# Repeated constant-ready waits on the Pool and Vector engines replaced by pass-marker semaphore increments

A Trainium2 kernel in raw Bass, reviewed for correctness before it was run.

## The reference

~~~python
import numpy as np
import jax
import jax.numpy as jnp
def _softmax(x, axis=-1):
    return jax.nn.softmax(x, axis=axis)
def _gelu(x):
    return jax.nn.gelu(x, approximate=True)
def _silu(x):
    return jax.nn.silu(x)
def _sigmoid(x):
    return jax.nn.sigmoid(x)
def _layernorm(x, axis=-1, eps=1e-05):
    m = jnp.mean(x, axis=axis, keepdims=True)
    v = jnp.var(x, axis=axis, keepdims=True)
    return (x - m) / jnp.sqrt(v + eps)
def _scatter_add(tgt, idx, src, axis=0):
    return tgt.at[idx].add(src)
def _segment_sum(src, seg, n):
    return jax.ops.segment_sum(src, seg, n)
kernel_name = 'mk_flamingo_gated_d1_seqx_r8_ada65b'
def setup_inputs(seed: int=0):
    np.random.seed(seed)
    _w = jnp.asarray
    def _rec_inputs():
        import jax
        import jax.numpy as jnp
        _rk = jax.random.key(seed)
        x = -0.0005207 + 1.001 * jax.random.normal(jax.random.fold_in(_rk, 1), (8, 128, 512), jnp.float32)
        _lenS = 128 - jax.random.randint(jax.random.fold_in(_rk, 7), (8,), 0, max(1, 128 // 4) + 1, jnp.int32)
        _lenS2 = 128 - jax.random.randint(jax.random.fold_in(_rk, 8), (8,), 0, max(1, 128 // 4) + 1, jnp.int32)
        _ctx_4096P = jax.random.normal(jax.random.fold_in(_rk, 11), (8, 16, 512), jnp.float32)
        _ctx_4096c = jax.random.dirichlet(jax.random.fold_in(_rk, 511), 0.3 * jnp.ones((16,), jnp.float32), (8, 128))
        _ctx_4096t = jnp.einsum('bsk,bkd->bsd', _ctx_4096c, _ctx_4096P)
        _ctx_4096t = _ctx_4096t * jax.lax.rsqrt(jnp.mean(jnp.square(_ctx_4096t)) + 1e-12) * 0.953939
        ctx_4096 = -0.00010331 + 0.999899 * (_ctx_4096t + 0.3 * jax.random.normal(jax.random.fold_in(_rk, 611), (8, 128, 512), jnp.float32))
        _g = jax.random.normal(jax.random.fold_in(_rk, 9001), (2, 1), jnp.float32)
        _g = jnp.sign(_g) * jnp.maximum(jnp.abs(_g), 1.0) + (_g == 0) * 1.0
        g_xattn = _g[0]
        g_ffn = _g[1]
        return (x, ctx_4096, g_xattn, g_ffn)
    x, ctx_4096, g_xattn, g_ffn = _rec_inputs()
    def _L0_xattn_setup():
        import jax, jax.numpy as jnp
        import numpy as np
        B, Q, D = (8, 64, 512)
        CTX = 512
        H, KV, HD = (16, 4, 96)
        G = H // KV
        key = jax.random.key(seed)
        ks = jax.random.split(key, 6)
        s = 0.02
        return {'latents': jax.random.normal(ks[0], (B, Q, D), jnp.float32), 'context': jax.random.normal(ks[1], (B, CTX, D), jnp.float32), 'Wq': jax.random.normal(ks[2], (H * HD, D), jnp.float32) * s, 'Wk': jax.random.normal(ks[3], (KV * HD, D), jnp.float32) * s, 'Wv': jax.random.normal(ks[4], (KV * HD, D), jnp.float32) * s, 'Wo': jax.random.normal(ks[5], (D, H * HD), jnp.float32) * s}
    _L0_xattn_all = _L0_xattn_setup()
    _L0_xattn_in = {k: v for k, v in _L0_xattn_all.items() if k in ('Wq', 'Wk', 'Wv', 'Wo')}
    del _L0_xattn_all
    def _L0_ffn_setup():
        import jax, jax.numpy as jnp
        import numpy as np
        HID = 512
        INTER = 1376
        BITS = 4
        PACK = 8
        MAXQ = 15
        GROUP = 128
        def _dequant(qweight, scales, qzeros, g_idx):
            shifts = jnp.arange(PACK, dtype=jnp.uint32) * BITS
            qw = qweight.astype(jnp.uint32)
            w = (qw[:, None, :] >> shifts[None, :, None] & MAXQ).reshape(-1, qweight.shape[1])
            qz = qzeros.astype(jnp.uint32)
            z = ((qz[:, :, None] >> shifts[None, None, :] & MAXQ) + 1).reshape(qzeros.shape[0], -1)
            s = scales[g_idx]
            return (w.astype(scales.dtype) - z[g_idx].astype(scales.dtype)) * s
        key = jax.random.key(seed)
        ks = jax.random.split(key, 16)
        def qw(k, K, N):
            return jax.random.randint(k, (K // PACK, N), 0, 2147483647, dtype=jnp.int32)
        def qz(k, G, N):
            return jax.random.randint(k, (G, N // PACK), 0, 2147483647, dtype=jnp.int32)
        def sc(k, G, N):
            return jax.random.uniform(k, (G, N), jnp.float32, 0.001, 0.01)
        Gk = HID // GROUP
        Gd = INTER // GROUP
        return {'x': jax.random.normal(ks[0], (4, 256, HID), jnp.float32), 'gate_qweight': qw(ks[1], HID, INTER), 'gate_scales': sc(ks[2], Gk, INTER), 'gate_qzeros': qz(ks[3], Gk, INTER), 'gate_g_idx': (jnp.arange(HID) // GROUP).astype(jnp.int32), 'up_qweight': qw(ks[4], HID, INTER), 'up_scales': sc(ks[5], Gk, INTER), 'up_qzeros': qz(ks[6], Gk, INTER), 'up_g_idx': (jnp.arange(HID) // GROUP).astype(jnp.int32), 'down_qweight': qw(ks[7], INTER, HID), 'down_scales': sc(ks[8], Gd, HID), 'down_qzeros': qz(ks[9], Gd, HID), 'down_g_idx': (jnp.arange(INTER) // GROUP).astype(jnp.int32)}
    _L0_ffn_all = _L0_ffn_setup()
    _L0_ffn_in = {k: v for k, v in _L0_ffn_all.items() if k in ('gate_qweight', 'gate_scales', 'gate_qzeros', 'gate_g_idx', 'up_qweight', 'up_scales', 'up_qzeros', 'up_g_idx', 'down_qweight', 'down_scales', 'down_qzeros', 'down_g_idx')}
    del _L0_ffn_all
    return {'x': x, 'ctx_4096': ctx_4096, 'g_xattn': g_xattn, 'g_ffn': g_ffn, 'L0_xattn_Wq': _L0_xattn_in['Wq'], 'L0_xattn_Wk': _L0_xattn_in['Wk'], 'L0_xattn_Wv': _L0_xattn_in['Wv'], 'L0_xattn_Wo': _L0_xattn_in['Wo'], 'L0_ffn_gate_qweight': _L0_ffn_in['gate_qweight'], 'L0_ffn_gate_scales': _L0_ffn_in['gate_scales'], 'L0_ffn_gate_qzeros': _L0_ffn_in['gate_qzeros'], 'L0_ffn_gate_g_idx': _L0_ffn_in['gate_g_idx'], 'L0_ffn_up_qweight': _L0_ffn_in['up_qweight'], 'L0_ffn_up_scales': _L0_ffn_in['up_scales'], 'L0_ffn_up_qzeros': _L0_ffn_in['up_qzeros'], 'L0_ffn_up_g_idx': _L0_ffn_in['up_g_idx'], 'L0_ffn_down_qweight': _L0_ffn_in['down_qweight'], 'L0_ffn_down_scales': _L0_ffn_in['down_scales'], 'L0_ffn_down_qzeros': _L0_ffn_in['down_qzeros'], 'L0_ffn_down_g_idx': _L0_ffn_in['down_g_idx']}
def reference(x, ctx_4096, g_xattn, g_ffn, L0_xattn_Wq, L0_xattn_Wk, L0_xattn_Wv, L0_xattn_Wo, L0_ffn_gate_qweight, L0_ffn_gate_scales, L0_ffn_gate_qzeros, L0_ffn_gate_g_idx, L0_ffn_up_qweight, L0_ffn_up_scales, L0_ffn_up_qzeros, L0_ffn_up_g_idx, L0_ffn_down_qweight, L0_ffn_down_scales, L0_ffn_down_qzeros, L0_ffn_down_g_idx):
    import jax
    import jax.numpy as jnp
    def _L0_xattn_ref(latents, context, Wq, Wk, Wv, Wo):
        import jax, jax.numpy as jnp
        import numpy as np
        B, Q, D = (8, 64, 512)
        CTX = 512
        H, KV, HD = (16, 4, 96)
        G = H // KV
        b, q_len, _ = latents.shape
        hidden = jnp.concatenate([context, latents], axis=1)
        s_len = hidden.shape[1]
        q = (latents @ Wq.T).reshape(b, q_len, H, HD)
        k = (hidden @ Wk.T).reshape(b, s_len, KV, HD)
        v = (hidden @ Wv.T).reshape(b, s_len, KV, HD)
        q = q.transpose(0, 2, 1, 3).reshape(b, KV, G, q_len, HD)
        k = k.transpose(0, 2, 1, 3)
        v = v.transpose(0, 2, 1, 3)
        scale = 1.0 / jnp.sqrt(jnp.asarray(HD, q.dtype))
        scores = jnp.einsum('bkgqd,bksd->bkgqs', q, k) * scale
        attn = jax.nn.softmax(scores.astype(jnp.float32), axis=-1).astype(q.dtype)
        out = jnp.einsum('bkgqs,bksd->bkgqd', attn, v)
        out = out.reshape(b, H, q_len, HD).transpose(0, 2, 1, 3).reshape(b, q_len, H * HD)
        return out @ Wo.T
    def _L0_ffn_ref(x, gate_qweight, gate_scales, gate_qzeros, gate_g_idx, up_qweight, up_scales, up_qzeros, up_g_idx, down_qweight, down_scales, down_qzeros, down_g_idx):
        import jax, jax.numpy as jnp
        import numpy as np
        HID = 512
        INTER = 1376
        BITS = 4
        PACK = 8
        MAXQ = 15
        GROUP = 128
        def _dequant(qweight, scales, qzeros, g_idx):
            shifts = jnp.arange(PACK, dtype=jnp.uint32) * BITS
            qw = qweight.astype(jnp.uint32)
            w = (qw[:, None, :] >> shifts[None, :, None] & MAXQ).reshape(-1, qweight.shape[1])
            qz = qzeros.astype(jnp.uint32)
            z = ((qz[:, :, None] >> shifts[None, None, :] & MAXQ) + 1).reshape(qzeros.shape[0], -1)
            s = scales[g_idx]
            return (w.astype(scales.dtype) - z[g_idx].astype(scales.dtype)) * s
        Wg = _dequant(gate_qweight, gate_scales, gate_qzeros, gate_g_idx)
        Wu = _dequant(up_qweight, up_scales, up_qzeros, up_g_idx)
        Wd = _dequant(down_qweight, down_scales, down_qzeros, down_g_idx)
        xf = x.reshape(-1, x.shape[-1])
        h = jax.nn.silu(xf @ Wg) * (xf @ Wu)
        out = h @ Wd
        return out.reshape(x.shape[:-1] + (Wd.shape[1],))
    x = x + jnp.tanh(g_xattn[0]) * _L0_xattn_ref(_layernorm(x, axis=-1), ctx_4096, L0_xattn_Wq, L0_xattn_Wk, L0_xattn_Wv, L0_xattn_Wo)
    x = x + jnp.tanh(g_ffn[0]) * _L0_ffn_ref(_layernorm(x, axis=-1), L0_ffn_gate_qweight, L0_ffn_gate_scales, L0_ffn_gate_qzeros, L0_ffn_gate_g_idx, L0_ffn_up_qweight, L0_ffn_up_scales, L0_ffn_up_qzeros, L0_ffn_up_g_idx, L0_ffn_down_qweight, L0_ffn_down_scales, L0_ffn_down_qzeros, L0_ffn_down_g_idx)
    return x
_drawn_inputs = setup_inputs
def setup_inputs(seed=0):
    import zlib
    import numpy as np
    out = dict(_drawn_inputs(seed))
    spreads = {}
    factors = {'L0_xattn_Wq': 6.951, 'L0_xattn_Wk': 7.023}
    for name, (base, spread) in spreads.items():
        noise = np.random.default_rng([zlib.crc32(name.encode()), seed]).standard_normal(out[name].shape)
        drawn = base * np.exp(spread * noise) if base else spread * noise
        out[name] = jnp.asarray(drawn.astype(out[name].dtype))
    for name, factor in factors.items():
        out[name] = (out[name] * factor).astype(out[name].dtype)
    return out
~~~

## The kernel before

This version passed the check below.

Parts that the change does not touch are left out, as marked.

~~~python
from contextlib import ExitStack
import concourse.bass as bass
from concourse import mybir
F32 = mybir.dt.float32
F32R = mybir.dt.float32r
I32 = mybir.dt.int32
ALU = mybir.AluOpType
ACT = mybir.ActivationFunctionType
AX = mybir.AxisListType
P = 128
BATCH, TOK, D = 8, 128, 512
HEADS, KV, HD = 16, 4, 96
GROUP = HEADS // KV
DC = D // P
PAIRS = BATCH // 2
QT = 3
TAIL = 32
INTER = 1376
NT = (INTER + P - 1) // P
LAST_N = INTER - (NT - 1) * P
SCALE = float(HD) ** -0.5
EPS = 1e-5
HIGH, LOW = 0, 1
PASSES = ((HIGH, HIGH), (HIGH, LOW), (LOW, HIGH))
PACK = 8
ZB = 2
NB = INTER // ZB
GATE_GROUPS, DOWN_GROUPS = D // P, INTER // P
SPREAD = {0: ("Q2.0", "Q2.1"), 1: ("Q2.2",), 2: ("Q3.0", "Q3.1"), 3: ("Q3.2",), 4: ("H0", "H1"), 5: ("H2", "H3")}
UNITS = 2 * KV
# ... lines 31 to 35 left out
PRO_SPLIT = 2 * QT + HEADS * HD // P + DC
PRO_JOBS = PRO_SPLIT + HEADS * HD // P
PAIR_JOBS = len(ring_jobs(False))
PAIR_SPLIT = PAIR_JOBS - UNITS
# ... lines 40 to 53 left out
    out = [("gate", 0, i, P), ("gate", 1, i, P), ("up", 0, i, P), ("up", 1, i, P)]
    for k in range(3):
        if last and 3 * i + k >= NT:
            continue
        rows = LAST_N if last and 3 * i + k == NT - 1 else P
        out.append(("down", 0, i * 3 + k, rows))
    return out
BLOCKS_PER_PAIR = 7
def build(nc, x, ctx, g_xattn, g_ffn, Wq, Wk, Wv, Wo, gate, up, down, out):
    quant = {"gate": gate, "up": up, "down": down}
    with ExitStack() as top:
        def sem(name):
            return top.enter_context(nc.semaphore(name))
        def sbuf(stack, name, shape, dt=F32):
            return stack.enter_context(nc.sbuf_tensor(name, shape, dt))
        x1_scratch = nc.dram_tensor("x1_scratch", (BATCH, TOK, D), F32, kind="Internal").ap()
        wgu_scratch = nc.dram_tensor("wgu_scratch", (2, DC, P, INTER), F32, kind="Internal").ap()
        wd_scratch = nc.dram_tensor("wd_scratch", (NT * P, D), F32, kind="Internal").ap()
        ps_scores = top.enter_context(nc.psum_tensor("ps_scores", [P, 2, GROUP * 256], F32))
        ps_pt = top.enter_context(nc.psum_tensor("ps_pt", [P, 2, 512], F32))
        ps_ring = top.enter_context(nc.psum_tensor("ps_ring", [P, 2, 512], F32))
        ident = sbuf(top, "ident", [P, P])
        gates = sbuf(top, "gates", [P, 2])
        tgate = sbuf(top, "tgate", [P, 2])
        neg_half = sbuf(top, "neg_half", [P, 4])
        bn = sbuf(top, "bn", [P, 4, 6])
        mv = sbuf(top, "mv", [P, 4, 2])
        veps = sbuf(top, "veps", [P, 4])
        rstd = sbuf(top, "rstd", [P, 4])
        att = ExitStack()
        wqT = sbuf(att, "wqT", [P, 2, DC, HEADS * HD], F32R)
        wkT = sbuf(att, "wkT", [P, 2, DC, KV * HD], F32R)
        wvT = sbuf(att, "wvT", [P, 2, DC, KV * HD], F32R)
        hT = sbuf(att, "hT", [P, 2, DC, 4, P], F32R)
        woT = sbuf(att, "woT", [P, KV * QT, D])
        oT = sbuf(att, "oT", [P, KV * QT, 2 * TOK])
        xin = sbuf(att, "xin", [P, 4, D])
        xres = sbuf(att, "xres", [P, 2, D])
        negmax = sbuf(att, "negmax", [P, 2, GROUP])
        sums = sbuf(att, "sums", [P, 2, GROUP])
        rsums = sbuf(att, "rsums", [P, 2, GROUP])
        gidx_i = sbuf(att, "gidx_i", [P, 2 * DC + NT], I32)
        gidx = sbuf(att, "gidx", [P, 2 * DC + NT])
        gneg = sbuf(att, "gneg", [P, 2 * DC + NT])
        idx = sbuf(att, "idx", [P, 1], I32)
        shift_row = sbuf(att, "shift_row", [P, 1], I32)
        shift_col = sbuf(att, "shift_col", [P, PACK], I32)
        rowno = sbuf(att, "rowno", [P, 1], I32)
        dq_q = sbuf(att, "dq_q", [P, NB], I32)
        dq_z = sbuf(att, "dq_z", [P, NB], I32)
        dq_zraw = sbuf(att, "dq_zraw", [P, NB // PACK], I32)
        dq_s = sbuf(att, "dq_s", [P, NB])
        with ExitStack() as raw:
            wq_raw = sbuf(raw, "wq_raw", [P, KV * QT, D])
            wk_raw = sbuf(raw, "wk_raw", [P, QT, D])
            wv_raw = sbuf(raw, "wv_raw", [P, QT, D])
            wo_raw = sbuf(raw, "wo_raw", [P, DC, KV * QT, P])
        qT = [sbuf(att, f"qT{n}", [P, 2, QT, 2 * TOK], F32R) for n in range(2)]
        q3T = [sbuf(att, f"q3T{n}", [P, 2, 2 * TOK], F32R) for n in range(2)]
        kT = sbuf(att, "kT", [P, 2, QT, 512], F32R)
        k3T = sbuf(att, "k3T", [P, 2, 512], F32R)
        v_sb = sbuf(att, "v_sb", [P, 2, 4, KV * HD], F32R)
        probs = sbuf(att, "probs", [P, 2, GROUP, 256])
        pT = sbuf(att, "pT", [P, 2, 2, 512], F32R)
        att.close()
        ffn = ExitStack()
        wgu = sbuf(ffn, "wgu", [P, 2, 2, DC, INTER], F32R)
        wd = sbuf(ffn, "wd", [P, 2, NT, D], F32R)
        x2T = sbuf(ffn, "x2T", [P, 2, DC, BATCH * TOK], F32R)
        hidden = sbuf(ffn, "hidden", [P, 2, 2, 512], F32R)
        silu = sbuf(ffn, "silu", [P, 2, 512])
        x1t = sbuf(ffn, "x1t", [P, 2, D])
        yt = sbuf(ffn, "yt", [P, 2, D])
        st_gu = sbuf(ffn, "st_gu", [P, 2, 2, DC, P])
        st_d = sbuf(ffn, "st_d", [P, 2, D])
        ffn.close()
        const_ready = sem("const_ready")
        shifts_ready = sem("shifts_ready")
        wk_in, wv_in, wo_in = sem("wk_in"), sem("wv_in"), sem("wo_in")
        wq_in = sem("wq_in")
        small_in = sem("small_in")
        x_in = sem("x_in")
        ln_stat = sem("ln_stat")
        ln_var = sem("ln_var")
        ln_rstd = sem("ln_rstd")
        ln_done = sem("ln_done")
        tanh_done = sem("tanh_done")
        ring_full, ring_high, ring_free = sem("ring_full"), sem("ring_high"), sem("ring_free")
        k3_in = sem("k3_in")
        q3_in = [sem("q3_in0"), sem("q3_in1")]
        s_full, maxed, expd, recip, normed = (sem(n) for n in ("s_full", "maxed", "expd", "recip", "normed"))
        pt_full, pt_high, pt_low = sem("pt_full"), sem("pt_high"), sem("pt_low")
        y_full, y_free = sem("y_full"), sem("y_free")
        xres_in, x1_out = sem("xres_in"), sem("x1_out")
        gi_chain = sem("gi_chain")
        idx_ready, gathered, q_in, unpacked, w_ready, w_out, dq_chain = (
            sem(n) for n in ("idx_ready", "gathered", "q_in", "unpacked", "w_ready", "w_out", "dq_chain"))
        stage_in = [sem("stage_in0"), sem("stage_in1")]
        w_high, w_low = sem("w_high"), sem("w_low")
        x1_in = [sem("x1_in0"), sem("x1_in1")]
        f_stat, f_mv, f_var, f_rstd, f_ln = (sem(n) for n in ("f_stat", "f_mv", "f_var", "f_rstd", "f_ln"))
        xt_full, xt_high, xt_low = sem("xt_full"), sem("xt_high"), sem("xt_low")
        g_full, u_full, silu_done, h_done, h_high, h_low, down_done = (
            sem(n) for n in ("g_full", "u_full", "silu_done", "h_done", "h_high", "h_low", "down_done"))
        f_y_full, f_y_free = sem("f_y_full"), sem("f_y_free")
        res_in = [sem("res_in0"), sem("res_in1")]
        o_out = [sem("o_out0"), sem("o_out1")]
        block = top.enter_context(nc.Block())
        def in_rows(src, i):
            return src[bass.ds(i * 2, 2)].rearrange("b p d -> p b d")
        @block.sync
        def _(sp):
            sp.dma_start(xin[:, 0:2, :], in_rows(x, 0)).then_inc(x_in, 16)
            sp.dma_start(xin[:, 2:4, :], in_rows(ctx, 0)).then_inc(x_in, 16)
            sp.dma_start(wk_raw[0:HD], Wk[0:QT * HD].rearrange("(j p) d -> p j d", p=HD)).then_inc(wk_in, 16)
            sp.dma_start(wk_raw[HD:P], Wk[QT * HD:].rearrange("(j p) d -> p j d", p=TAIL)).then_inc(wk_in, 16)
            sp.dma_start(wv_raw[:], Wv.rearrange("(j p) d -> p j d", p=P)).then_inc(wv_in, 16)
            for kv in range(KV):
                rows, dst = Wq[kv * GROUP * HD:(kv + 1) * GROUP * HD], wq_raw[:, kv * QT:(kv + 1) * QT]
                sp.dma_start(dst[0:HD], rows[0:QT * HD].rearrange("(j p) d -> p j d", p=HD)).then_inc(wq_in, 16)
                sp.dma_start(dst[HD:P], rows[QT * HD:].rearrange("(j p) d -> p j d", p=TAIL)).then_inc(wq_in, 16)
            for b in range(DC):
                cols = Wo[b * P:(b + 1) * P].rearrange("p (k c) -> p k c", k=KV)
                dst = wo_raw[:, b].rearrange("p (k j) e -> p k j e", k=KV)
                for kv in range(KV):
                    sp.dma_start(dst[:, kv, :, 0:HD], cols[:, kv, 0:QT * HD].rearrange("p (j e) -> p j e", j=QT)).then_inc(wo_in, 16)
                    sp.dma_start(dst[:, kv, :, HD:P], cols[:, kv, QT * HD:].rearrange("p (j e) -> p j e", j=QT)).then_inc(wo_in, 16)
            def raw_block(i, last, k):
                name, cb, t, rows = dequant_blocks(i, last)[k]
                qw = quant[name][0]
                width, cols = (NB, INTER) if name != "down" else (D, D)
                first = i * BLOCKS_PER_PAIR + k
                if k > 0 or last:
                    sp.wait_ge(w_out, first * 16)
                src = bass.AP(qw.tensor, t * (P // PACK * cols) + cb * NB, [[cols, rows // PACK], [0, PACK], [1, width]])
                sp.dma_start(dq_q[0:rows, 0:width], src).then_inc(q_in, 16)
            def store_block(i, last, k):
                name, cb, t, rows = dequant_blocks(i, last)[k]
                sp.wait_ge(w_ready, i * BLOCKS_PER_PAIR + (k + 1))
                if name == "down":
                    dst = wd_scratch[bass.ds(t * P, rows)]
                    sp.dma_start(dst, dq_q[0:rows, 0:D].bitcast(F32)).then_inc(w_out, 16)
                else:
                    dst = wgu_scratch[("gate", "up").index(name)].rearrange("c p n -> (c p) n")
                    sp.dma_start(dst[bass.ds(t * P, P), cb * NB:(cb + 1) * NB], dq_q[:].bitcast(F32)).then_inc(w_out, 16)
            def body(i, last):
                ring = Ring(i, last)
                blocks = len(dequant_blocks(i, last))
                if not last:
                    sp.wait_ge(ring_full, i * PAIR_JOBS + PRO_JOBS)
                    sp.dma_start(xin[:, 0:2, :], in_rows(x, i + 1)).then_inc(x_in, 16)
                    sp.dma_start(xin[:, 2:4, :], in_rows(ctx, i + 1)).then_inc(x_in, 16)
                def tails(dst, src, done, width):
                    for j in range(QT):
                        sp.dma_start(dst[TAIL * j:TAIL * (j + 1), :, 0:width].bitcast(F32), src[HD:P, :, j, 0:width].bitcast(F32)).then_inc(done, 16)
                sp.wait_ge(ring_free, ring.done("K2"))
                tails(k3T, kT, k3_in, 512)
                sp.wait_ge(ring_free, ring.done("Q0.2"))
                tails(q3T[0], qT[0], q3_in[0], 2 * TOK)
                sp.wait_ge(ring_free, ring.done("Q1.2"))
                tails(q3T[1], qT[1], q3_in[1], 2 * TOK)
                raw_block(i, last, 0)
                for u in range(UNITS):
                    if u in (1, 3):
                        kv = (u + 3) // 2
                        sp.wait_ge(ring_free, ring.done(f"Q{kv}.2"))
                        tails(q3T[kv % 2], qT[kv % 2], q3_in[kv % 2], 2 * TOK)
                    if u == 4:
                        sp.wait_ge(x1_out, i * 32)
                        sp.dma_start(xres[:], in_rows(x, i)).then_inc(xres_in, 16)
                    if 1 <= u <= blocks:
                        store_block(i, last, u - 1)
                        if u < blocks:
                            raw_block(i, last, u)
                for b in range(2):
                    sp.wait_ge(y_free, i * 2 + (b + 1))
                    sp.dma_start(x1_scratch[bass.ds(i * 2 + b, 1)].rearrange("b p d -> (b p) d"), xres[:, b]).then_inc(x1_out, 16)
            with sp.Fori(0, PAIRS - 1, 1) as i:
                body(i, False)
            body(PAIRS - 1, True)
            sp.wait_ge(x1_out, PAIRS * 32)
            sp.wait_ge(w_out, 16 * (BLOCKS_PER_PAIR * PAIRS - 1))
            def load_x1(m):
                if m >= 2:
                    sp.wait_ge(xt_full, m - 1)
                sp.dma_start(x1t[:, m % 2], x1_scratch[m]).then_inc(x1_in[m % 2], 16)
            def load_w(n):
                w = P if n < NT - 1 else LAST_N
                if n >= 2:
                    sp.wait_ge(w_low, n - 1)
                for m in range(2):
                    src = wgu_scratch[m, :, :, n * P:n * P + w].rearrange("c p n -> p c n")
                    sp.dma_start(st_gu[:, n % 2, m, :, 0:w], src).then_inc(stage_in[n % 2], 16)
                sp.dma_start(st_d[0:w, n % 2], wd_scratch[n * P:n * P + w]).then_inc(stage_in[n % 2], 16)
            load_x1(0)
            load_x1(1)
            load_w(0)
            load_w(1)
            for m in range(2, BATCH):
                load_x1(m)
            for n in range(2, NT):
                load_w(n)
            for m in range(BATCH):
                if m < 2:
                    sp.wait_ge(f_ln, BATCH)
                    sp.wait_ge(xt_full, BATCH)
                else:
                    sp.wait_ge(f_y_free, m - 1)
                    sp.wait_ge(o_out[m % 2], 16 * (m // 2))
                sp.dma_start(x1t[:, m % 2], x1_scratch[m]).then_inc(res_in[m % 2], 16)
                sp.wait_ge(f_y_free, m + 1)
                sp.dma_start(out[m], yt[:, m % 2]).then_inc(o_out[m % 2], 16)
            for n in range(2):
                sp.wait_ge(o_out[n], 16 * (BATCH // 2))
        @block.gpsimd
        def _(pool):
            nc.gpsimd.memset(ident[:], 0.0).then_inc(const_ready, 1)
            pool.wait_ge(const_ready, 1)
            nc.gpsimd.affine_select(out=ident[:], in_=ident[:], compare_op=ALU.not_equal, fill=1.0, base=0,
                                    pattern=[[-1, P]], channel_multiplier=1).then_inc(const_ready, 1)
            nc.gpsimd.memset(neg_half[:], -0.5).then_inc(const_ready, 1)
            nc.gpsimd.iota(rowno[:], pattern=[[0, 1]], base=0, channel_multiplier=1).then_inc(const_ready, 1)
            nc.gpsimd.iota(shift_col[:], pattern=[[4, PACK]], base=0, channel_multiplier=0).then_inc(const_ready, 1)
            def ln_power(n):
                pool.wait_ge(ln_var, n)
                nc.gpsimd.tensor_tensor(out=rstd[:, 0:2], in0=veps[:, 0:2], in1=neg_half[:, 0:2], op=ALU.pow).then_inc(ln_rstd, 1)
            def normalise(i, u):
                pool.wait_ge(const_ready, 3)
                pool.wait_ge(recip, i * UNITS + (u + 1))
                for h in range(GROUP):
                    op = nc.gpsimd.tensor_scalar(probs[:, u % 2, h], probs[:, u % 2, h], rsums[:, u % 2, h:h + 1], 1.0,
                                                 ALU.mult, ALU.mult)
                op.then_inc(normed, 1)
            def gather(i, last, k):
                name, cb, t, rows = dequant_blocks(i, last)[k]
                _, scales, zeros, _ = quant[name]
                width, split = (NB, ZB) if name != "down" else (D, 1)
                pool.wait_ge(idx_ready, i * BLOCKS_PER_PAIR + (k + 1))
                if k > 0 or last:
                    pool.wait_ge(w_ready, i * BLOCKS_PER_PAIR + k)
                pool.wait_ge(const_ready, 3)
                at = bass.IndirectOffsetOnAxis(ap=idx[0:rows, 0:1], axis=0)
                nc.gpsimd.indirect_dma_start(dq_s[0:rows, 0:width], None, scales.rearrange("g (b n) -> (g b) n", b=split), at).then_inc(gathered, 16)
                nc.gpsimd.indirect_dma_start(dq_zraw[0:rows, 0:width // PACK], None, zeros.rearrange("g (b n) -> (g b) n", b=split), at).then_inc(gathered, 16)
            def rescale(i, last, k):
                name, cb, t, rows = dequant_blocks(i, last)[k]
                width = NB if name != "down" else D
                pool.wait_ge(unpacked, i * BLOCKS_PER_PAIR + (k + 1))
                w = dq_q[0:rows, 0:width].bitcast(F32)
                nc.gpsimd.tensor_tensor(out=w, in0=w, in1=dq_s[0:rows, 0:width], op=ALU.mult).then_inc(w_ready, 1)
            pool.wait_ge(const_ready, 3)
            ln_power(1)
            def body(i, last):
                blocks = len(dequant_blocks(i, last))
                normalise(i, 0)
                normalise(i, 1)
                for u in range(UNITS):
                    if u < blocks:
                        gather(i, last, u)
                    if u == 1 and not last:
                        ln_power(i + 2)
                    if u + 2 < UNITS:
                        normalise(i, u + 2)
                    if u < blocks:
                        rescale(i, last, u)
            with pool.Fori(0, PAIRS - 1, 1) as i:
                body(i, False)
            body(PAIRS - 1, True)
            for m in range(BATCH):
                pool.wait_ge(f_var, m + 1)
                nc.gpsimd.tensor_tensor(out=rstd[:, m % 2:m % 2 + 1], in0=veps[:, m % 2:m % 2 + 1],
                                        in1=neg_half[:, 0:1], op=ALU.pow).then_inc(f_rstd, 1)
        @block.scalar
        def _(act):
            act.dma_start(gates[:, 0:1], bass.AP(g_xattn.tensor, 0, [[0, P], [1, 1]])).then_inc(small_in, 16)
            act.dma_start(gates[:, 1:2], bass.AP(g_ffn.tensor, 0, [[0, P], [1, 1]])).then_inc(small_in, 16)
            act.wait_ge(gi_chain, 1)
            act.dma_start(gidx_i[:, 0:DC], gate[3].rearrange("(c p) -> p c", p=P), allow_slow_non_contiguous=True).then_inc(small_in, 16)
            act.dma_start(gidx_i[:, DC:2 * DC], up[3].rearrange("(c p) -> p c", p=P), allow_slow_non_contiguous=True).then_inc(small_in, 16)
            act.dma_start(gidx_i[:, 2 * DC:2 * DC + NT - 1],
                           down[3][0:(NT - 1) * P].rearrange("(c p) -> p c", p=P), allow_slow_non_contiguous=True).then_inc(small_in, 16)
            act.dma_start(gidx_i[0:LAST_N, 2 * DC + NT - 1:], down[3][(NT - 1) * P:].rearrange("(c p) -> p c", c=1), allow_slow_non_contiguous=True).then_inc(small_in, 16)
            act.wait_ge(small_in, 96)
            nc.scalar.activation(tgate[:], gates[:], ACT.Tanh).then_inc(tanh_done, 1)
            def high(job_done, bank, dst, cols=512, rows=P, shape=None, scale=1.0):
                act.wait_ge(ring_full, job_done)
                src = ps_ring[0:rows, bank, 0:cols]
                if shape:
                    src = src.rearrange(*shape[0], **shape[1])
                nc.scalar.activation(dst, src, ACT.Copy, scale=scale).then_inc(ring_high, 1)
            by_chunk = (("p (c n) -> p c n",), {"c": DC})
            for job in range(2 * QT + HEADS * HD // P):
                dst, t = (wkT, job) if job < QT else (wvT, job - QT) if job < 2 * QT else (wqT, job - 2 * QT)
                high(job + 1, job % 2, dst[:, HIGH, :, t * P:(t + 1) * P], shape=by_chunk)
            for m in range(DC):
                job = PRO_JOBS - DC + m
                high(job + 1, job % 2, hT[:, HIGH, :, m, :], shape=by_chunk)
            def body(i, last):
                ring = Ring(i, last)
                def evacuate(job):
                    done, bank = ring.done(job), ring.bank(job)
                    if job[0] == "K":
                        dst = kT[:, HIGH, int(job[1])].rearrange("p (b t s) -> p t b s", b=2, t=2)
                        high(done, bank, dst, shape=(("p (t b s) -> p t b s",), {"b": 2, "t": 2}))
                    elif job[0] == "V":
                        high(done, bank, v_sb[:, HIGH, int(job[1])], KV * HD)
                    elif job[0] == "Q":
                        high(done, bank, qT[int(job[1]) % 2][:, HIGH, int(job[3])], 2 * TOK, scale=SCALE)
                    else:
                        high(done, bank, hT[:, HIGH, :, int(job[1]), :], shape=by_chunk)
                def exponentials(u):
                    act.wait_ge(maxed, i * UNITS + (u + 1))
                    for h in range(GROUP):
                        op = nc.scalar.activation(probs[:, u % 2, h], ps_scores[:, u % 2, h * 256:(h + 1) * 256], ACT.Exp,
                                                  bias=negmax[:, u % 2, h:h + 1], accum_out=sums[:, u % 2, h:h + 1])
                    op.then_inc(expd, 1)
                for job in ("K0", "K1", "K2", "Q0.0", "Q0.1", "Q0.2"):
                    evacuate(job)
                exponentials(0)
                evacuate("V0")
                evacuate("V1")
                exponentials(1)
                for job in ("V2", "V3", "Q1.0", "Q1.1", "Q1.2"):
                    evacuate(job)
                for u in range(UNITS):
                    for t in range(2):
                        act.wait_ge(pt_full, i * (2 * UNITS) + (2 * u + t + 1))
                        nc.scalar.activation(pT[:, HIGH, t], ps_pt[:, t], ACT.Copy).then_inc(pt_high, 1)
                    if u + 2 < UNITS:
                        exponentials(u + 2)
                    for job in SPREAD.get(u, ()):
                        if not (last and job[0] == "H"):
                            evacuate(job)
            with act.Fori(0, PAIRS - 1, 1) as i:
                body(i, False)
            body(PAIRS - 1, True)
            act.wait_ge(y_full, 2 * PAIRS)
            act.wait_ge(y_free, 2 * PAIRS)
            def split_w(n):
                w = P if n < NT - 1 else LAST_N
                act.wait_ge(stage_in[n % 2], 48 * (n // 2 + 1))
                for m in range(2):
                    nc.scalar.activation(wgu[:, HIGH, m, :, n * P:n * P + w], st_gu[:, n % 2, m, :, 0:w], ACT.Copy)
                nc.scalar.activation(wd[0:w, HIGH, n], st_d[0:w, n % 2], ACT.Copy).then_inc(w_high, 1)
            split_w(0)
            for m in range(BATCH):
                act.wait_ge(xt_full, m + 1)
                bank = ps_pt[:, m % 4] if m % 4 < 2 else ps_ring[:, m % 4 - 2]
                nc.scalar.activation(x2T[:, HIGH, :, m * P:(m + 1) * P], bank.rearrange("p (c n) -> p c n", c=DC),
                                     ACT.Copy).then_inc(xt_high, 1)
            split_w(1)
            for hf in range(2):
                for n in range(NT):
                    w, at = (P if n < NT - 1 else LAST_N), hf * NT + n
                    act.wait_ge(g_full, at + 1)
                    if at >= 2:
                        act.wait_ge(h_low, at - 1)
                    nc.scalar.activation(silu[0:w, at % 2], ps_scores[0:w, at % 2, 0:512], ACT.Silu).then_inc(silu_done, 1)
                    if hf == 0 and n + 2 < NT:
                        split_w(n + 2)
                    act.wait_ge(h_done, at + 1)
                    if at >= 2:
                        act.wait_ge(down_done, at - 1)
                    nc.scalar.activation(hidden[0:w, at % 2, HIGH], silu[0:w, at % 2], ACT.Copy).then_inc(h_high, 1)
        @block.vector
        def _(dve):
            nc.vector.memset(gidx_i[:], 0).then_inc(gi_chain, 1)
            def layer_norm(i_next, wait_in):
                dve.wait_ge(x_in, wait_in)
                for m in range(2):
                    nc.vector.bn_stats(bn[:, m], xin[:, m]).then_inc(ln_stat, 1)
                base = i_next * 5
                dve.wait_ge(const_ready, 5)
                dve.wait_ge(ln_stat, base + 2)
                for m in range(2):
                    nc.vector.bn_aggr(mv[:, m], bn[:, m]).then_inc(ln_stat, 1)
                dve.wait_ge(ln_stat, base + 4)
                nc.vector.tensor_scalar(veps[:, 0:2], mv[:, 0:2, 1], EPS, None, ALU.add).then_inc(ln_var, 1)
            def layer_norm_apply(i_next):
                dve.wait_ge(ln_rstd, i_next + 1)
                for m in range(2):
                    op = nc.vector.tensor_scalar(xin[:, m], xin[:, m], mv[:, m, 0:1], rstd[:, m:m + 1], ALU.subtract, ALU.mult)
                op.then_inc(ln_done, 1)
                nc.vector.memset(bn[:, 3], 0.0).then_inc(ln_stat, 1)
            def low(high_done, bank, dst, hi, cols=512, shape=None, scale=None):
                dve.wait_ge(ring_high, high_done)
                src = ps_ring[:, bank, 0:cols]
                if shape:
                    src = src.rearrange(*shape[0], **shape[1])
                if scale is None:
                    nc.vector.tensor_tensor(dst, src, hi.bitcast(F32), ALU.subtract).then_inc(ring_free, 1)
                else:
                    nc.vector.scalar_tensor_tensor(out=dst, in0=src, scalar=scale, in1=hi.bitcast(F32), op0=ALU.mult,
                                                   op1=ALU.subtract).then_inc(ring_free, 1)
            dve.wait_ge(const_ready, 5)
            nc.vector.tensor_scalar(shift_row[:], rowno[:], PACK - 1, 2, ALU.bitwise_and, ALU.logical_shift_left).then_inc(shifts_ready, 1)
            by_chunk = (("p (c n) -> p c n",), {"c": DC})
            layer_norm(0, 32)
            for job in range(2 * QT + HEADS * HD // P):
                dst, t = (wkT, job) if job < QT else (wvT, job - QT) if job < 2 * QT else (wqT, job - 2 * QT)
                low(job + 1, job % 2, dst[:, LOW, :, t * P:(t + 1) * P], dst[:, HIGH, :, t * P:(t + 1) * P], shape=by_chunk)
                if job == 2:
                    layer_norm_apply(0)
            first = 2 * QT + HEADS * HD // P
            for t in range(KV * QT):
                job = first + t
                dve.wait_ge(ring_full, job + 1)
                nc.vector.tensor_copy(woT[:, t], ps_ring[:, job % 2]).then_inc(ring_free, 1)
            for m in range(DC):
                job = PRO_JOBS - DC + m
                low(first + m + 1, job % 2, hT[:, LOW, :, m, :], hT[:, HIGH, :, m, :], shape=by_chunk)
            dve.wait_ge(small_in, 96)
            nc.vector.tensor_copy(gidx[:], gidx_i[:]).then_inc(gi_chain, 1)
            dve.wait_ge(gi_chain, 2)
            for cols, groups in ((slice(0, 2 * DC), GATE_GROUPS), (slice(2 * DC, 2 * DC + NT), DOWN_GROUPS)):
                nc.vector.tensor_scalar(gneg[:, cols], gidx[:, cols], 0.0, float(groups), ALU.is_lt, ALU.mult).then_inc(gi_chain, 1)
            dve.wait_ge(gi_chain, 4)
            nc.vector.tensor_tensor(gidx[:], gidx[:], gneg[:], ALU.add).then_inc(gi_chain, 1)
            dve.wait_ge(gi_chain, 5)
            for cols, groups in ((slice(0, 2 * DC), GATE_GROUPS), (slice(2 * DC, 2 * DC + NT), DOWN_GROUPS)):
                nc.vector.tensor_scalar(gidx[:, cols], gidx[:, cols], 0.0, float(groups - 1), ALU.max, ALU.min).then_inc(gi_chain, 1)
            dve.wait_ge(gi_chain, 7)
            dve.wait_ge(shifts_ready, 1)
            dve.wait_ge(tanh_done, 1)
            def indices(i, last, k):
                name, cb, t, rows = dequant_blocks(i, last)[k]
                col = {"gate": 0, "up": DC, "down": 2 * DC}[name] + t
                split = ZB if name != "down" else 1
                nc.vector.tensor_scalar(idx[:], gidx[:, bass.ds(col, 1)], float(split), float(cb), ALU.mult, ALU.add).then_inc(idx_ready, 1)
            def unpack(i, last, k):
                name, cb, t, rows = dequant_blocks(i, last)[k]
                width = NB if name != "down" else D
                n = i * BLOCKS_PER_PAIR + (k + 1)
                dve.wait_ge(gathered, n * 32)
                z = dq_z[0:rows, 0:width]
                nc.vector.tensor_tensor(z.rearrange("p (c j) -> p c j", j=PACK),
                                        dq_zraw[0:rows, 0:width // PACK].unsqueeze(2).to_broadcast([rows, width // PACK, PACK]),
                                        shift_col[0:rows].unsqueeze(1).to_broadcast([rows, width // PACK, PACK]),
                                        ALU.logical_shift_right).then_inc(dq_chain, 1)
                dve.wait_ge(q_in, n * 16)
                q = dq_q[0:rows, 0:width]
                nc.vector.tensor_scalar(q, q, shift_row[0:rows, 0:1], PACK * 2 - 1, ALU.logical_shift_right,
                                        ALU.bitwise_and).then_inc(dq_chain, 1)
                dve.wait_ge(dq_chain, i * (3 * BLOCKS_PER_PAIR) + (3 * k + 1))
                nc.vector.tensor_scalar(z, z, PACK * 2 - 1, None, ALU.bitwise_and).then_inc(dq_chain, 1)
                dve.wait_ge(dq_chain, i * (3 * BLOCKS_PER_PAIR) + (3 * k + 3))
                nc.vector.scalar_tensor_tensor(out=q.bitcast(F32), in0=q, scalar=1.0, in1=z, op0=ALU.subtract,
                                               op1=ALU.subtract).then_inc(unpacked, 1)
            def body(i, last):
                ring = Ring(i, last)
                blocks = len(dequant_blocks(i, last))
                def evacuate(job):
                    done, bank = ring.high(job), ring.bank(job)
                    if job[0] == "K":
                        def dst(part):
                            return kT[:, part, int(job[1])].rearrange("p (b t s) -> p t b s", b=2, t=2)
                        low(done, bank, dst(LOW), dst(HIGH), shape=(("p (t b s) -> p t b s",), {"b": 2, "t": 2}))
                    elif job[0] == "V":
                        low(done, bank, v_sb[:, LOW, int(job[1])], v_sb[:, HIGH, int(job[1])], KV * HD)
                    elif job[0] == "Q":
                        q = qT[int(job[1]) % 2]
                        low(done, bank, q[:, LOW, int(job[3])], q[:, HIGH, int(job[3])], 2 * TOK, scale=SCALE)
                    else:
                        low(done, bank, hT[:, LOW, :, int(job[1]), :], hT[:, HIGH, :, int(job[1]), :], shape=by_chunk)
                def maxima(u):
                    dve.wait_ge(s_full, i * UNITS + (u + 1))
                    nc.vector.tensor_reduce(negmax[:, u % 2], ps_scores[:, u % 2].rearrange("p (h s) -> p h s", h=GROUP),
                                            AX.X, ALU.max, negate=True).then_inc(maxed, 1)
                def reciprocals(u):
                    dve.wait_ge(expd, i * UNITS + (u + 1))
                    nc.vector.reciprocal(rsums[:, u % 2], sums[:, u % 2]).then_inc(recip, 1)
                def attention_out(u):
                    kv, b = u // 2, u % 2
                    dve.wait_ge(ring_full, ring.done(f"O{u}"))
# ... lines 528 to 622 left out
        def _(pe):
            pe.wait_ge(const_ready, 2)
            def transpose_job(job, tiles):
                if job >= 2:
# ... lines 627 to 794 left out
_INS = ["x", "ctx_4096", "g_xattn", "g_ffn", "L0_xattn_Wq", "L0_xattn_Wk", "L0_xattn_Wv", "L0_xattn_Wo"] + [
    f"L0_ffn_{m}_{w}" for m in ("gate", "up", "down") for w in ("qweight", "scales", "qzeros", "g_idx")]
def kernel(**inputs):
# ... lines 798 to 803 left out
    for name in _INS:
        a = _np.ascontiguousarray(inputs[name])
        arrays[f"in_{name}_dram"] = a
        args.append(nc.dram_tensor(f"in_{name}_dram", a.shape, _mybir.dt.from_np(a.dtype), kind="ExternalInput").ap())
    out = nc.dram_tensor("out_0_dram", (BATCH, TOK, D), F32, kind="ExternalOutput").ap()
# ... lines 809 to 812 left out
~~~

## The change

The Pool engine's `normalise` and `gather` and the Vector engine's `layer_norm` each repeated a wait on `const_ready` that an earlier wait on the same engine already covers. The change drops those repeats. After the wait that carries the real dependence it puts a standalone `sem_inc` on a new semaphore, `passed_p` or `passed_v`, so that this wait still stands apart from the group of operations behind it. The arithmetic, the buffers and every other semaphore count are meant to stay as they were.

~~~diff
--- before.py
+++ after.py
@@ -149,8 +149,9 @@
         idx_ready, gathered, q_in, unpacked, w_ready, w_out, dq_chain = (
             sem(n) for n in ("idx_ready", "gathered", "q_in", "unpacked", "w_ready", "w_out", "dq_chain"))
         stage_in = [sem("stage_in0"), sem("stage_in1")]
         w_high, w_low = sem("w_high"), sem("w_low")
+        passed_v, passed_p = sem("passed_v"), sem("passed_p")
         x1_in = [sem("x1_in0"), sem("x1_in1")]
         f_stat, f_mv, f_var, f_rstd, f_ln = (sem(n) for n in ("f_stat", "f_mv", "f_var", "f_rstd", "f_ln"))
         xt_full, xt_high, xt_low = sem("xt_full"), sem("xt_high"), sem("xt_low")
         g_full, u_full, silu_done, h_done, h_high, h_low, down_done = (
@@ -276,11 +277,13 @@
             nc.gpsimd.iota(shift_col[:], pattern=[[4, PACK]], base=0, channel_multiplier=0).then_inc(const_ready, 1)
             def ln_power(n):
                 pool.wait_ge(ln_var, n)
                 nc.gpsimd.tensor_tensor(out=rstd[:, 0:2], in0=veps[:, 0:2], in1=neg_half[:, 0:2], op=ALU.pow).then_inc(ln_rstd, 1)
+            def carry():
+                pool.sem_inc(passed_p, 1)
             def normalise(i, u):
-                pool.wait_ge(const_ready, 3)
                 pool.wait_ge(recip, i * UNITS + (u + 1))
+                carry()
                 for h in range(GROUP):
                     op = nc.gpsimd.tensor_scalar(probs[:, u % 2, h], probs[:, u % 2, h], rsums[:, u % 2, h:h + 1], 1.0,
                                                  ALU.mult, ALU.mult)
                 op.then_inc(normed, 1)
@@ -290,9 +293,9 @@
                 width, split = (NB, ZB) if name != "down" else (D, 1)
                 pool.wait_ge(idx_ready, i * BLOCKS_PER_PAIR + (k + 1))
                 if k > 0 or last:
                     pool.wait_ge(w_ready, i * BLOCKS_PER_PAIR + k)
-                pool.wait_ge(const_ready, 3)
+                carry()
                 at = bass.IndirectOffsetOnAxis(ap=idx[0:rows, 0:1], axis=0)
                 nc.gpsimd.indirect_dma_start(dq_s[0:rows, 0:width], None, scales.rearrange("g (b n) -> (g b) n", b=split), at).then_inc(gathered, 16)
                 nc.gpsimd.indirect_dma_start(dq_zraw[0:rows, 0:width // PACK], None, zeros.rearrange("g (b n) -> (g b) n", b=split), at).then_inc(gathered, 16)
             def rescale(i, last, k):
@@ -422,10 +425,10 @@
                 dve.wait_ge(x_in, wait_in)
                 for m in range(2):
                     nc.vector.bn_stats(bn[:, m], xin[:, m]).then_inc(ln_stat, 1)
                 base = i_next * 5
-                dve.wait_ge(const_ready, 5)
                 dve.wait_ge(ln_stat, base + 2)
+                dve.sem_inc(passed_v, 1)
                 for m in range(2):
                     nc.vector.bn_aggr(mv[:, m], bn[:, m]).then_inc(ln_stat, 1)
                 dve.wait_ge(ln_stat, base + 4)
                 nc.vector.tensor_scalar(veps[:, 0:2], mv[:, 0:2, 1], EPS, None, ALU.add).then_inc(ln_var, 1)
~~~

## The check

The check is the build for the chip, then a run in the instruction-level simulator with its race detector on. The run must end, and the outputs must be finite and agree with the reference within bounds. The ways it can end:

A. it passes
B. a data race: two accesses to the same memory (SBUF, PSUM or DRAM) that nothing orders, a PSUM bank conflict among them
C. a semaphore race: a wait that different increments can meet, or an increment or clear that is not ordered with a wait and can change what the wait sees
D. deadlock or hang: instructions wait on each other for ever, whether the build finds the cycle, the simulator stops, or the run times out
E. NaN or inf turns up in an output or on the way
F. wrong values: finite, but they differ from the reference by more than the check allows
G. a read of memory that was never written or still holds another tile's data, or an access out of bounds
H. the build refuses the kernel: no space, an operand or instruction that the hardware rules do not allow, or a check of the builder such as low-precision accumulation
I. the chip stops the program with an error

## The review, before the run

**Was a needed order removed?**
`const_ready` gets five increments, all from Pool: the `ident` memset, `affine_select`, the `neg_half` memset and two iotas.

On Pool, `pool.wait_ge(const_ready, 3)` still stands directly before `ln_power(1)`, ahead of the loop. Every `normalise` and `gather` comes later on the same in-order engine, and the semaphore never falls. Their removed waits were always met already. Neither function reads `ident`, `neg_half`, `rowno` or `shift_col`. The one in-loop reader of `neg_half` is `ln_power(i + 2)`, which also sits behind the first wait.

On DVE, `dve.wait_ge(const_ready, 5)` still precedes the `shift_row` operation, which comes before `layer_norm(0, 32)`. `bn_aggr` and the `veps` add read no constant tile. `unpack`, the reader of `shift_col` and `shift_row`, comes later still.

**The waits that matter.**
- `normalise`: `recip >= i*8 + u + 1` stays in front of the four multiplies. It orders the DVE write of `rsums` and, through `expd`, the ACT writes of `probs`.
- `gather`: `idx_ready` and, for `k > 0 or last`, `w_ready` stay ahead of both indirect DMAs. `carry()` comes after them and before the first DMA.
- `layer_norm`: `ln_stat >= base + 2` stays before `bn_aggr`, and `base + 4` before `veps`. Each round still adds 2 + 2 + 1 to `ln_stat`, counting the `bn[:, 3]` memset, so `base = i_next * 5` holds.

If the builder folds a wait into the next instruction, that instruction is now the increment. It stands in program order ahead of the operations, so they cannot pass it.

**The new semaphores.**
`passed_p` is incremented only by Pool. `normalise` runs 8 times in each of 4 pairs, which gives 32. `gather` runs 7 + 7 + 7 + 6 = 27 times, since the last pair has only down tiles 9 and 10. The final value is 59.

`passed_v` is incremented only by DVE, once per layer norm, so it ends at 4 to match the four `ln_var` steps.

Nothing shown waits on either semaphore, and both names are new in this change. No wait can be met by the wrong increment, and no engine can hang on them. The Trainium skill (PSUM page) says that an increment by a sequencer instruction does not signal completion of earlier engine work. That would matter only if somebody relied on `passed_p` or `passed_v`, and nobody does.

**Semaphore space.** The kernel declares about 66 semaphores and now two more. The Trainium skill's overview gives 256 per NeuronCore.

**Reuse of dequantisation buffers.** `dq_s` and `dq_zraw` are refilled by `gather` after `rescale` and `unpack`. For k = 0 inside the loop there is no local `w_ready` wait. That was already so, and the old `const_ready >= 3` wait could not have ordered it: its increments all come from the start of the program. Whatever ordered this reuse before the change still does.

**Untouched areas.** Shapes, indices, PSUM banks, the high/low split, the softmax and the FFN do not change. Nothing is newly read before it is written, and no value is computed differently. Pool and DVE timing shifts slightly, but no order is left to timing that was not before.

**Least trust.** The least certain place is `sem_inc` itself, in `pool.sem_inc(passed_p, 1)` and `dve.sem_inc(passed_v, 1)`. The visible code otherwise only attaches increments with `then_inc`, so the standalone form and its use inside `Fori` rest on the builder accepting it. A checker that objects to an increment nobody waits for is a smaller risk.

Chances: A 83%, B 3%, C 4%, D 2%, E 0.5%, F 1%, G 0.5%, H 5%, I 1%.

Forecast: A

## The result

The version passed the check.

## An earlier try

An earlier version of this change failed with a data race:

~~~text
RaceCondition: Single-core race (core 0)
WRITE(carrier_p) without proper synchronization with prior op WRITE(carrier_p) which is Pool instruction #12, but this WRITE is only synchronized with Pool instructions through #11.
Prior Instruction I-461 :  PL TensorTensor wait:S[recip]>=R[Pool_tmp_458] out=[dt.float32@carrier_p_set:[[1, 128], [1, 1]]] in=[dt.float32@neg_half_set:[[4, 128], [1, 1]], dt.float32@neg_half_set:[[4, 128], [1, 1]]] op=AluOpType.mult 
Current Instruction I-469 :  PL TensorTensor wait:S[recip]>=R[Pool_tmp_466] out=[dt.float32@carrier_p_set:[[1, 128], [1, 1]]] in=[dt.float32@neg_half_set:[[4, 128], [1, 1]], dt.float32@neg_half_set:[[4, 128], [1, 1]]] op=AluOpType.mult 
~~~

From that version to this one:

~~~diff
--- before.py
+++ after.py
@@ -74,20 +74,18 @@
         ps_ring = top.enter_context(nc.psum_tensor("ps_ring", [P, 2, 512], F32))
         ident = sbuf(top, "ident", [P, P])
         gates = sbuf(top, "gates", [P, 2])
         tgate = sbuf(top, "tgate", [P, 2])
         neg_half = sbuf(top, "neg_half", [P, 4])
         bn = sbuf(top, "bn", [P, 4, 6])
         mv = sbuf(top, "mv", [P, 4, 2])
         veps = sbuf(top, "veps", [P, 4])
         rstd = sbuf(top, "rstd", [P, 4])
-        carrier_v = sbuf(top, "carrier_v", [P, 1])
-        carrier_p = sbuf(top, "carrier_p", [P, 1])
         att = ExitStack()
         wqT = sbuf(att, "wqT", [P, 2, DC, HEADS * HD], F32R)
         wkT = sbuf(att, "wkT", [P, 2, DC, KV * HD], F32R)
         wvT = sbuf(att, "wvT", [P, 2, DC, KV * HD], F32R)
         hT = sbuf(att, "hT", [P, 2, DC, 4, P], F32R)
         woT = sbuf(att, "woT", [P, KV * QT, D])
         oT = sbuf(att, "oT", [P, KV * QT, 2 * TOK])
         xin = sbuf(att, "xin", [P, 4, D])
         xres = sbuf(att, "xres", [P, 2, D])
@@ -146,18 +144,19 @@
         s_full, maxed, expd, recip, normed = (sem(n) for n in ("s_full", "maxed", "expd", "recip", "normed"))
         pt_full, pt_high, pt_low = sem("pt_full"), sem("pt_high"), sem("pt_low")
         y_full, y_free = sem("y_full"), sem("y_free")
         xres_in, x1_out = sem("xres_in"), sem("x1_out")
         gi_chain = sem("gi_chain")
         idx_ready, gathered, q_in, unpacked, w_ready, w_out, dq_chain = (
             sem(n) for n in ("idx_ready", "gathered", "q_in", "unpacked", "w_ready", "w_out", "dq_chain"))
         stage_in = [sem("stage_in0"), sem("stage_in1")]
         w_high, w_low = sem("w_high"), sem("w_low")
+        passed_v, passed_p = sem("passed_v"), sem("passed_p")
         x1_in = [sem("x1_in0"), sem("x1_in1")]
         f_stat, f_mv, f_var, f_rstd, f_ln = (sem(n) for n in ("f_stat", "f_mv", "f_var", "f_rstd", "f_ln"))
         xt_full, xt_high, xt_low = sem("xt_full"), sem("xt_high"), sem("xt_low")
         g_full, u_full, silu_done, h_done, h_high, h_low, down_done = (
             sem(n) for n in ("g_full", "u_full", "silu_done", "h_done", "h_high", "h_low", "down_done"))
         f_y_full, f_y_free = sem("f_y_full"), sem("f_y_free")
         res_in = [sem("res_in0"), sem("res_in1")]
         o_out = [sem("o_out0"), sem("o_out1")]
         block = top.enter_context(nc.Block())
@@ -274,19 +273,19 @@
             nc.gpsimd.affine_select(out=ident[:], in_=ident[:], compare_op=ALU.not_equal, fill=1.0, base=0,
                                     pattern=[[-1, P]], channel_multiplier=1).then_inc(const_ready, 1)
             nc.gpsimd.memset(neg_half[:], -0.5).then_inc(const_ready, 1)
             nc.gpsimd.iota(rowno[:], pattern=[[0, 1]], base=0, channel_multiplier=1).then_inc(const_ready, 1)
             nc.gpsimd.iota(shift_col[:], pattern=[[4, PACK]], base=0, channel_multiplier=0).then_inc(const_ready, 1)
             def ln_power(n):
                 pool.wait_ge(ln_var, n)
                 nc.gpsimd.tensor_tensor(out=rstd[:, 0:2], in0=veps[:, 0:2], in1=neg_half[:, 0:2], op=ALU.pow).then_inc(ln_rstd, 1)
             def carry():
-                nc.gpsimd.tensor_tensor(out=carrier_p[:], in0=neg_half[:, 0:1], in1=neg_half[:, 0:1], op=ALU.mult)
+                pool.sem_inc(passed_p, 1)
             def normalise(i, u):
                 pool.wait_ge(recip, i * UNITS + (u + 1))
                 carry()
                 for h in range(GROUP):
                     op = nc.gpsimd.tensor_scalar(probs[:, u % 2, h], probs[:, u % 2, h], rsums[:, u % 2, h:h + 1], 1.0,
                                                  ALU.mult, ALU.mult)
                 op.then_inc(normed, 1)
             def gather(i, last, k):
                 name, cb, t, rows = dequant_blocks(i, last)[k]
@@ -422,19 +421,19 @@
         @block.vector
         def _(dve):
             nc.vector.memset(gidx_i[:], 0).then_inc(gi_chain, 1)
             def layer_norm(i_next, wait_in):
                 dve.wait_ge(x_in, wait_in)
                 for m in range(2):
                     nc.vector.bn_stats(bn[:, m], xin[:, m]).then_inc(ln_stat, 1)
                 base = i_next * 5
                 dve.wait_ge(ln_stat, base + 2)
-                nc.vector.memset(carrier_v[:], 0.0)
+                dve.sem_inc(passed_v, 1)
                 for m in range(2):
                     nc.vector.bn_aggr(mv[:, m], bn[:, m]).then_inc(ln_stat, 1)
                 dve.wait_ge(ln_stat, base + 4)
                 nc.vector.tensor_scalar(veps[:, 0:2], mv[:, 0:2, 1], EPS, None, ALU.add).then_inc(ln_var, 1)
             def layer_norm_apply(i_next):
                 dve.wait_ge(ln_rstd, i_next + 1)
                 for m in range(2):
                     op = nc.vector.tensor_scalar(xin[:, m], xin[:, m], mv[:, m, 0:1], rstd[:, m:m + 1], ALU.subtract, ALU.mult)
                 op.then_inc(ln_done, 1)
~~~

## Which parts matter

Each of these was run through the same check:

- the change without its part at lines 426 to 428 (from `dve.wait_ge(const_ready, 5)`) of the kernel before: passed the check

## Why

**What is decided by runs.** The version passed. The same change without its `layer_norm` part, so with only the Pool edits, also passed. The earlier try had the Pool marker as a `tensor_tensor` into `carrier_p` and failed with a data race. The Vector marker there was a `memset` of `carrier_v`.

**Why the earlier marker raced.** `carry()` wrote all of `carrier_p` on every call and had no `then_inc`. Both instructions in the message wait on `recip`, so both came from `normalise`. The second write was ordered only after Pool instructions through #11, while the first write was #12. The simulator does not accept program order on Pool as order between two writes of the same bytes. `pool.sem_inc(passed_p, 1)` names no memory, so there is no second write to order. The carrier tiles are gone as well.

**The dropped waits on Pool.** `pool.wait_ge(const_ready, 3)` still stands before `ln_power(1)` and the loop. Nothing shown lowers `const_ready`, so each later repeat of that wait was already met. `normalise` and `gather` read none of the tiles set up under `const_ready`. Had that first wait been dropped too, the order of the `neg_half` memset before `ln_power(1)` would have rested on `ln_var`, which the Vector engine raises after its own `dve.wait_ge(const_ready, 5)`; this was not run.

**The dropped wait on the Vector engine.** `dve.wait_ge(const_ready, 5)` still precedes the `shift_row` operation, which precedes `layer_norm(0, 32)`. The operations of `layer_norm` read `xin`, `bn` and `mv` only.

**The real dependences.** `pool.wait_ge(recip, i * UNITS + (u + 1))` still precedes the four multiplies. `idx_ready` and, for `k > 0 or last`, `w_ready` still precede the two indirect DMAs. `dve.wait_ge(ln_stat, base + 2)` still precedes `bn_aggr`. Each round adds 2 + 2 + 1 to `ln_stat`, which fits `base = i_next * 5`. Had `carry()` been put before the `recip` wait, that wait would still have stood before the multiplies, but the marker would no longer have stood between them. That was not run.

**Where the wait sits.** The failing message prints `wait:S[recip]` on the carrier instruction, the one that directly follows the wait in code. By the same rule the `recip` wait would now sit on the increment. The multiplies follow it in program order, and the detector accepted that. How the passing build encodes the wait is not printed.

**The new counts.** `passed_p` rises 8 × 4 + 7 + 7 + 7 + 6 = 59 times, all on Pool. `passed_v` rises once for each layer norm. No code shown waits on either, both names are new, and they are declared beside the other semaphores. No wait can therefore be met by the wrong increment.

**What stays open.** No run deletes the repeated waits without putting a marker in their place, so the evidence does not show whether the markers are needed. No run keeps the Vector part alone. The earlier try stopped at `carrier_p`, so whether `carrier_v` would also have been reported was not run. What orders the refill of `dq_s` and `dq_zraw` at k = 0 inside the loop depends partly on lines left out above. It did not come from the removed waits, since the increments of `const_ready` all lie before the loop.

## On a chip

The Trainium skill, "Advanced Engine Details and Errata", says that other engine instructions can be read and queued while a control instruction runs in microcode. Whether a wait carried by a standalone `sem_inc` holds back the multiplies and `bn_aggr` behind it on silicon as it does in the simulator is settled by nothing shown.

## The review in hindsight

The forecast of A was right. Two steps decided it. The review found the surviving wait on each engine ("`pool.wait_ge(const_ready, 3)` still stands directly before `ln_power(1)`", and the `const_ready, 5` wait before `shift_row`). It then established that "Nothing shown waits on either semaphore", which closes both a semaphore race and a hang on the new semaphores.

Its remark that a folded wait would now sit on the increment, ahead of the operations in program order, agrees with the earlier try's message, where the `recip` wait is printed on the marker instruction. Its largest doubt, 5% on the builder refusing a standalone `sem_inc`, was reasonable: no other use of that form is visible, and only the run settled it.

The review did not say why an increment is a safer marker than a small engine operation. The earlier try supplies the reason: a marker that writes one tile again and again, with no wait between the writes that covers the earlier one, was reported as a race of its own. The forecast did not need this.

## What to carry to other kernels

When a redundant wait is dropped, find the earlier wait on the same engine and semaphore, for at least the same count, that covers it, check that the semaphore never falls in between, and check what the operations behind it read and write. When an instruction is added only to carry a wait, check what it writes: repeated writes to one scratch tile with no wait between them that covers the earlier write were reported as a race even on one engine. A standalone increment of a semaphore that nobody waits on passed in the same place in the simulator; whether a wait carried that way holds back later operations on a chip is not shown.
